# A change to a kernel

A Trainium2 kernel in raw Bass. Each change is traced through the code before it is run; then its result is given, and at the end why.

## The inputs

From the reference program:

~~~python
kernel_name = 'mk_adj_resnorm_d2_adj_r2_2d63a9'
~~~

The reference program's inputs, by name, type and shape:

~~~text
x: float32 [3327, 128]
adj: float32 [3327, 3327]
L0_gnn_W1: float32 [64, 128]
L0_gnn_W2: float32 [64, 64]
L0_gnn_W3: float32 [64, 128]
L0_gnn_U1: float32 [2, 128, 128]
L0_gnn_U2: float32 [2, 128, 128]
L0_gnn_ln_g: float32 [128]
L0_gnn_ln_b: float32 [128]
L1_gnn_gat_W: float32 [3, 128, 128]
L1_gnn_gat_a: float32 [3, 256, 1]
L1_gnn_edge_Wih: float32 [384, 128]
L1_gnn_edge_Whh: float32 [384, 128]
L1_gnn_edge_bih: float32 [384]
L1_gnn_edge_bhh: float32 [384]
L1_gnn_node_Wih: float32 [384, 128]
L1_gnn_node_Whh: float32 [384, 128]
L1_gnn_node_bih: float32 [384]
L1_gnn_node_bhh: float32 [384]
~~~

## The kernel

This version passes the check below. Parts that the changes do not touch are left out, as marked.

~~~python
from contextlib import ExitStack
import concourse.bass as bass
from concourse import mybir
F32 = mybir.dt.float32
I32 = mybir.dt.int32
BF16 = mybir.dt.bfloat16
ALU = mybir.AluOpType
ACT = mybir.ActivationFunctionType
AX = mybir.AxisListType
P = 128
NEG = -9.0e15
EPS = 1e-5
# ... lines 13 to 19 left out
SEG = (256, 64)
FINE_SEG = 16
ROUND_SEG = 128
SORTED = 48
# ... lines 24 to 27 left out
    def sb(name, shape, dt=F32):
        return ctx.enter_context(nc.sbuf_tensor(name, shape, dt))
    def ps(name, shape, dt=F32):
        return ctx.enter_context(nc.psum_tensor(name, shape, dt))
    def sem(name):
        return ctx.enter_context(nc.semaphore(name))
# ... lines 34 to 45 left out
def load_flag(eng, w, flag, regs):
    for q in range(4):
        eng.reg_load(regs[q], w["flag_int"][32 * q:32 * q + 1, 0:1])
# ... lines 49 to 56 stand in the diff
    while side ** 3 < times:
        side += 1
    with eng.If(eng.snap(flag) > least):
        with eng.Fori(0, side):
# ... lines 61 to 73 left out
        self.width = width
        self.scalars = sb("scalars", [P, len(self.NAMES), 2])
        n_fine = -(-width // FINE_SEG)
        self.fine = sb("cand", [P, n_fine, 8])
        self.cand = [self.fine[:, k * (n_fine // 2):(k + 1) * (n_fine // 2), :] for k in range(2)]
# ... lines 79 to 93 left out
        self.work = sb("work", [P, width + 8])
# ... lines 95 to 114 left out
        def tops(k):
            return self.cand[k][:, 0:n_seg, :].rearrange("p a b -> p (a b)")
# ... lines 117 to 127 left out
    def begin(self, eng, tiles=2):
# ... lines 129 to 132 left out
        both, one = self.both, self.one
        last, tau = self.sorted[:, :, SORTED - 1], self.sorted[:, :, SORTED]
        tops = [self.sorted[:, k, 0:SORTED] for k in range(2)]
# ... lines 136 to 165 left out
        width = cand[0].shape[1]
# ... lines 167 to 175 left out
        step = FIRST_STEP
# ... lines 177 to 229 left out
    def end(self, eng, both_ways, tiles=2, spills=False):
# ... lines 231 to 286 left out
        cand = self.round_cand[:, :, :].rearrange("p a b -> p (a b)")
        work, spare = self.work[:, 0:self.width], self.work[:, 0:n_seg * 8]
# ... lines 289 to 305 left out
        step = FIRST_STEP
# ... lines 307 to 382 left out
        eng.match_replace(out=self.work[:, :], in_to_replace=self.hits[:, k, 8 * n:8 * n + 8], in_values=src,
                          imm_value=BIG_E)
    def drop_ties(self, eng, k):
        eng.match_replace(out=self.work[:, ::-1], in_to_replace=self.drops[:, k, :], in_values=self.work[:, ::-1],
                          imm_value=-1.0)
# ... lines 388 to 391 left out
    def select(self, eng, k, e_pad, kind, flag, regs, both_ways, found=False):
# ... lines 393 to 450 left out
def layer0(nc, d, dims, H, ident):
    N, NP, T = dims
    PAIRS = T // 2
    CH = 512
    SEGS = [-(-NP // g) for g in SEG]
# ... lines 456 to 469 stand in the diff
        adj = [sb(f"adj{i}", [P, NP]) for i in range(2)]
# ... lines 471 to 483 stand in the diff
        inv_sums = sb("inv_sums", [P, T])
# ... lines 485 to 491 stand in the diff
        accR, taken, accA = rows_bank[:, 0:P + 1], taken_bank[:, 0:P + 1], small_bank[:, 3 * P:4 * P]
        xz = ps("xz", [P, 4, P])
        xt, zp = xz[:, 0:2, :], xz[:, 2:4, :]
        flagT = small_bank[0:1, 0:2 * P].rearrange("p (k n) -> p k n", k=2)
        slots = small_bank[:, 2 * P:2 * P + 4]
        place_banks = lg + tr
# ... lines 498 to 507 stand in the diff
        qs_ready, qs_free = sem("l0_qs_ready"), sem("l0_qs_free")
        lg_ready, lg_free = sem("l0_lg_ready"), sem("l0_lg_free")
# ... lines 510 to 518 left out
        zA_ready, zsA_ready = sem("l0_zA_ready"), sem("l0_zsA_ready")
        addedA = sem("l0_addedA")
# ... lines 521 to 525 left out
        taken_h1_ready, taken_q_made = sem("l0_taken_h1_ready"), sem("l0_taken_q_made")
        taken_q_ready = sem("l0_taken_q_ready")
# ... lines 528 to 531 left out
# ... lines 532 to 538 stand in the diff
            return (p + step * PAIRS) * 2 + slot
        def over_pairs(eng, pair, tail=1):
            with eng.Fori(0, (PAIRS - tail) // 2) as pp:
# ... lines 542 to 547 stand in the diff
        def units_of(p, hop):
            if at(p, TURN):
# ... lines 550 to 553 left out
# ... lines 554 to 581 stand in the diff
                            eng.wait_ge(adj_free, seq(hop, q, k) + 1)
                            eng.dma_start(adj[k][:, :], d["adjT"][bass.ds((q * 2 + k) * P, P), :]).then_inc(adj_loaded[k], 16)
                eng.wait_ge(addedA, 2 * PAIRS)
                eng.wait_ge(addedR, UNITS)
            @block.gpsimd
# ... lines 587 to 613 stand in the diff
                        eng.sem_inc(addedA, 1)
# ... lines 615 to 625 left out
                    def add_rows(u, hop):
                        q = u - hop * PAIRS
                        eng.wait_ge(zsR_ready, u + 1)
                        eng.tensor_tensor(H[:, bass.ds(q * 2, 2), :], H[:, bass.ds(q * 2, 2), :], zsR[:, :, :], ALU.add)
                        eng.drain()
                        eng.sem_inc(addedR, 1)
                    def pair(p, b, rest):
# ... lines 633 to 638 stand in the diff
                        eng.wait_ge(w_ready, seq(step, p, 0))
# ... lines 640 to 661 left out
                    def make_grid():
                        eng.memset(upto, 0.0)
# ... lines 664 to 669 stand in the diff
                        eng.affine_select(out=upto, in_=upto, compare_op=ALU.is_gt, fill=1.0, base=0,
# ... lines 671 to 681 stand in the diff
# ... lines 682 to 684 left out
            def _(eng):
# ... lines 686 to 714 stand in the diff
                    def rows(u, hop):
                        xf = XR[0] if hop == 0 else XR[2]
                        for k in range(2):
# ... lines 718 to 722 left out
                            for j in range(T):
                                mm = eng.matmul(accR[:, :], adj[k][:, j * P:(j + 1) * P], xf[:, j, :],
# ... lines 725 to 747 left out
                    def make_grid():
                        eng.wait_ge(grid_ready, 1)
                        eng.matmul(small_bank[:, 0:P], ones, upto, start=True, stop=True)
                        eng.matmul(small_bank[:, P:P + 1], upto, ones[:, 0:1], start=True, stop=True)\
                           .then_inc(grid_made, 1)
                        eng.wait_ge(grid_copied, 1)
                        eng.matmul(taken, hot[0], XR[0][:, 0, :], start=True, stop=False)
                    def take_rows(p):
                        eng.wait_ge(slots_ready, p + 1)
                        for k in range(2):
                            mm = eng.matmul(taken, hot[k],
# ... lines 759 to 761 left out
                    def project_taken():
                        eng.wait_ge(taken_copied, 1)
                        eng.wait_ge(zsA_ready, turn_of(step, PAIRS - 1) + 1)
                        eng.wait_ge(zsR_ready, LATE[0][0])
                        eng.transpose(xt[:, 0, :], taken_rows[:, 0:P], ident[:, :]).then_inc(taken_turned, 1)
# ... lines 767 to 773 stand in the diff
                        eng.wait_ge(xTA_ready, turn_of(step, PAIRS) + 1)
                        eng.matmul(zp[:, 0, :], xT[:, 0, :], UT[:, 1, step, :], start=True, stop=True).then_inc(zA_ready, 1)
                    def place_taken():
                        eng.wait_ge(home_ready, 1)
                        eng.wait_ge(lg_free, 2 + chunk(step, PAIRS, 0, NC - 1) + 1)
# ... lines 779 to 813 left out
                    def attend(p, b, k):
                        for c in range(NC + 1):
                            attend_part(p, b, k, c)
                    def turn_attended(p):
                        eng.wait_ge(rowA_ready, seq(step, p, 1) + 2)
                        eng.wait_ge(zsA_ready, turn_of(step, p) + 1)
                        for k in range(2):
                            mm = eng.transpose(xt[:, k, :], rowA[k][:, :], ident[:, :])
                        mm.then_inc(xtA_ready, 1)
                    def update(p):
                        eng.wait_ge(xTA_ready, turn_of(step, p) + 1)
# ... lines 825 to 854 stand in the diff
                            turn_rows(u, s)
                            update_rows(u, hop)
                    def pair_with_rows(p, b, rest, hop, next_hop):
# ... lines 858 to 880 left out
                    def late_rows():
                        rows(LATE[0][0], 1)
                        rows(LATE[1][0], 1)
                        eng.wait_ge(zsA_ready, turn_of(step, PAIRS - 1) + 2)
                        update_all_rows(LATE[0:1], 1)
# ... lines 886 to 908 stand in the diff
                        turn_flags(0)
# ... lines 910 to 916 stand in the diff
            def _(eng):
                eng.sem_inc(lg_free, 2)
                eng.sem_inc(rowA_ready, 1)
# ... lines 920 to 936 stand in the diff
                    def exps(p, b, k):
                        eng.wait_ge(negmax_ready, seq(step, p, k) + 1)
                        eng.activation(e[b][k][:, 0:N], e[b][k][:, 0:N], ACT.Exp, bias=negmax[k],
                                       accum_out=total[k])
                    def exp_tops(p):
                        eng.wait_ge(tops_ready, turn_of(step, p) + 1)
                        if at(p, PAIRS):
                            tops = find.fine[:, :, :].rearrange("p a b -> p (a b)")
                            eng.activation(tops, tops, ACT.Exp, bias=negmax[0])
                        for k in range(0 if at(p, PAIRS) else 2):
                            tops = (find.sorted[:, k, :] if step == 0 else
                                    find.cand[k][:, 0:SEGS[1], :].rearrange("p a b -> p (a b)"))
                            eng.activation(tops, tops, ACT.Exp, bias=negmax[k])
                        eng.drain()
                        eng.sem_inc(e_ready, 1)
# ... lines 952 to 986 left out
                    def copy_attended(p, b, k):
                        for c in range(NC):
                            copy_weights(p, k, c)
                        copy_row(p, b, k)
                    def copy_turned_attended(p):
                        eng.wait_ge(xtA_ready, turn_of(step, p) + 1)
                        eng.activation(xT[:, :, :], xt, ACT.Copy).then_inc(xTA_ready, 1)
                    def copy_update(p):
# ... lines 995 to 1002 stand in the diff
                            copy_weights(p, 0, c)
                        copy_row(p, b, 0)
                        for c in range(NC):
                            copy_weights(p, 1, c)
                            if rest and c == 2:
                                exps(p + 1, 1 - b, 1)
                            if rest and c == 3:
# ... lines 1010 to 1021 stand in the diff
                    def copy_taken():
                        eng.wait_ge(taken_ready, PAIRS)
                        eng.activation(taken_rows, taken, ACT.Copy).then_inc(taken_copied, 1)
                        eng.wait_ge(taken_turned, 1)
                        eng.activation(taken_T, xt[:, 0, :], ACT.Copy).then_inc(taken_T_ready, 1)
                        eng.wait_ge(taken_h1_made, 1)
# ... lines 1028 to 1034 stand in the diff
                            copy_update_rows(u)
                    def exps_of(p, b):
                        exps(p, b, 0)
                        exps(p, b, 1)
                        exp_tops(p)
# ... lines 1040 to 1051 stand in the diff
                            copy_logits(p + 2, b, 0)
                            copy_logits(p + 2, b, 1)
                        if rest:
# ... lines 1055 to 1071 left out
                    def copy_updated_taken():
                        eng.wait_ge(xtA_ready, turn_of(step, PAIRS) + 1)
# ... lines 1074 to 1119 stand in the diff
                        eng.tensor_scalar(negmax[k], rowmax[k], -1.0, None, ALU.mult).then_inc(negmax_ready, 1)
# ... lines 1121 to 1150 left out
                        eng.tensor_tensor(find.both("slot"), slots[:, 0:2], spilled, ALU.mult)
# ... lines 1152 to 1155 left out
                            eng.tensor_scalar(hot[k], slot_no, find.one("slot", k), None, ALU.is_equal)
# ... lines 1157 to 1164 left out
                    def select(p, b, k):
                        find.select(eng, k, e[b][k][:, :], kinds[k], flag, regs, step == 1,
                                    found=step == 1 and not at(p, PAIRS))
                        if step == 1:
                            eng.tensor_tensor(kept[k], kept[k], find.one("blank" if at(p, PAIRS) else "spilled", k),
                                              ALU.add)
                            eng.drain()
                        eng.reciprocal(inv_kept[b][k], kept[k]).then_inc(w_ready, 1)
# ... lines 1173 to 1177 left out
                    def pair(p, b, rest):
                        search(p)
                        read_flags(p)
                        select(p, b, 0)
                        if rest:
                            tops(p + 1, 1 - b, 0)
                        select(p, b, 1)
                        if rest:
                            tops(p + 1, 1 - b, 1)
                            give_tops()
# ... lines 1188 to 1219 left out
                        eng.sem_inc(home_ready, 1)
# ... lines 1221 to 1227 stand in the diff
                        eng.tensor_scalar(negmax[0], rowmax[0], -1.0, None, ALU.mult).then_inc(negmax_ready, 1)
# ... lines 1229 to 1240 left out
                        eng.wait_ge(flagT_ready, turn_of(step, PAIRS) + 1)
# ... lines 1242 to 1248 stand in the diff
                            eng.wait_ge(placed, c + 1)
# ... lines 1250 to 1257 stand in the diff
                    else:
                        number_rows()
                        over_pairs_with_rows(eng, pair_with_rows, ahead=0)
                        taken_batch()
def normalize_and_sum(nc, d, dims, H, ident, diag, epm, negs):
    N, NP, T = dims
# ... lines 1264 to 1266 left out
    NC = -(-T // 4)
    with ExitStack() as ctx:
        sb, ps, sem = scope(nc, ctx)
# ... lines 1270 to 1282 left out
        WT = sb("gat_WT_s", [P, HEADS, P])
# ... lines 1284 to 1299 left out
        loaded, stored = sem("g_loaded"), sem("g_stored")
# ... lines 1301 to 1371 left out
                def project():
                    eng.wait_ge(hT_ready, NC)
                    eng.wait_ge(v_ready, 1)
                    for j in range(T):
                        mm = eng.matmul(yp[:, j, :], hT[:, j * P:(j + 1) * P],
                                        V[:, :, :].rearrange("p a b -> p (a b)"), start=True, stop=True)
                    mm.then_inc(y_summed, 1)
# ... lines 1379 to 1514 left out
def attention(nc, d, dims, H, ident, epm, negs):
    N, NP, T = dims
    HEADS = 3
    PAIRS = T // 2
    NC = -(-NP // 512)
    PER_PAIR = 2 * HEADS * NC
    BANKS = 6
    RING = 6
    LEAD = BANKS - 1
    order = [(k, h) for k in range(2) for h in range(HEADS)]
    with ExitStack() as ctx:
        sb, ps, sem = scope(nc, ctx)
# ... lines 1527 to 1532 left out
        W = sb("gat_W_s", [P, HEADS, P])
# ... lines 1534 to 1548 left out
        loaded = sem("a_loaded")
# ... lines 1550 to 1571 left out
        def seq(p, n):
            return p * 2 * HEADS + n
        def chunk(p, g):
            return p * PER_PAIR + g
        def over_pairs(eng, pair):
            pair(0, True, False)
            with eng.Fori(1, PAIRS - 1) as p:
                pair(p, False, False)
            pair(PAIRS - 1, False, True)
# ... lines 1581 to 1654 left out
                def project(p, n):
                    k, h = order[n]
                    if h == HEADS - 1:
                        t = p * 2 + k
                        eng.wait_ge(rowsT_ready, seq(p, n) + 1)
                        eng.wait_ge(sup_copied, t)
                        for g in range(HEADS):
                            mm = eng.matmul(sup, W[:, g, :], rowsT[:, g, :],
                                            start=(g == 0), stop=(g == HEADS - 1))
                        mm.then_inc(sup_ready, 1)
# ... lines 1665 to 1720 left out
                def pair(p, first, last):
                    for n in range(len(order)):
                        before = None if first and n == 0 else (p, n - 1) if n else (p - 1, len(order) - 1)
                        if before is not None:
                            copy_rows(*before)
                        if n + 2 < len(order) or not last:
                            exp(p, n + 2)
                        if before is not None:
                            copy_turned(*before)
# ... lines 1730 to 1800 left out
                def pair(p, first, last):
                    for n in range(len(order)):
                        if n + 2 < len(order) or not last:
                            logits(p, n + 2, first and n == 0)
                        inverse(p, n)
                        weigh(p, n, first)
# ... lines 1807 to 1809 left out
def gates_and_output(nc, d, dims, H, ident, diag):
    N, NP, T = dims
    CH = 512
    NC = -(-NP // CH)
    UNITS = 2 * NC
    with ExitStack() as ctx:
        sb, ps, sem = scope(nc, ctx)
        hT = sb("o_hT", [P, NP])
        support = [sb(f"o_support{g}", [P, NP]) for g in range(2)]
        OT = sb("o_OT", [P, NP])
# ... lines 1820 to 1844 left out
        def cols(c):
            return slice(c * CH, c * CH + width(c))
# ... lines 1847 to 1990 left out
def program(nc, d, dims):
    N, NP, T = dims
    with ExitStack() as ctx:
        sb, ps, sem = scope(nc, ctx)
        H = sb("H", [P, T, P])
# ... lines 1996 to 2003 left out
def kernel(x, adj, L0_gnn_W1, L0_gnn_W2, L0_gnn_W3, L0_gnn_U1, L0_gnn_U2, L0_gnn_ln_g, L0_gnn_ln_b,
# ... lines 2005 to 2010 left out
    N, D = x.shape
    T = -(-N // P)
    T += T % 2
    NP = T * P
# ... lines 2015 to 2043 left out
~~~

## The check

Each version is built for the chip and then run in the instruction-level simulator with its race detector on. The run must end, and the outputs must be finite and agree with the reference within bounds. A version can fail by a data race, a semaphore race, a deadlock, NaN or inf, wrong values, a read of memory that it has not written, or a refusal by the build. The simulator fills memory that was never written with NaN and refuses most reads of bytes that still belong to an earlier tile.

## Change 1, to the kernel above

~~~diff
--- before.py
+++ after.py
@@ -49,8 +49,8 @@
     eng.reg_alu(flag, regs[0], regs[1], ALU.max)
     eng.reg_alu(flag, flag, regs[2], ALU.max)
     eng.reg_alu(flag, flag, regs[3], ALU.max)
-def segment_tops(eng, src, width, cand, seg):
-    for n in range(-(-width // seg)):
+def segment_tops(eng, src, width, cand, seg, begun=0):
+    for n in range(begun, -(-width // seg)):
         eng.max(cand[:, n, :], src[:, n * seg:min((n + 1) * seg, width)])
 def while_over(eng, flag, least, times, body):
     side = 1
@@ -456,14 +456,15 @@
     NC = -(-NP // CH)
     DA = d["W2T"].shape[0]
     PROJ = 3 * NC
-    STEP_CH = PROJ + T * NC
+    FIRST_PROJ = NC + 2
+    WHOLE = NC - 1
     UNITS = 2 * PAIRS
     TURN = PAIRS // 2
     def cols(c, end=NP):
         return slice(c * CH, min((c + 1) * CH, end))
     with ExitStack() as ctx:
         sb, ps, sem = scope(nc, ctx)
-        qT = sb("qT", [DA, NP])
+        qT = sb("qT", [P, NP])
         kT = sb("kT", [P, NP])
         XT = sb("XT", [P, NP])
         XR = [sb(f"XR{i}", [P, T, P + 1]) for i in range(3)]
@@ -471,13 +472,14 @@
         e = [[sb(f"e{b}{k}", [P, NP + 8]) for k in range(2)] for b in range(2)]
         wT = [sb(f"wT{i}", [P, CH]) for i in range(2)]
         find = Search(sb, NP)
-        h1 = find.work[0:DA, 0:NP]
+        h1 = XR[2][0:DA, :, :].rearrange("p a n -> p (a n)")[:, 0:NP]
+        half_of = (slice(0, DA), slice(DA, 2 * DA))
         rowmax, negmax, total, kept = (
             [find.one(n, k) for k in range(2)] for n in ("rowmax", "negmax", "total", "kept"))
         inv_kept = [[find.one(f"inv_kept{b}", k) for k in range(2)] for b in range(2)]
         W1T = sb("W1T", [P, DA])
-        W2T = sb("W2T", [DA, DA])
-        W3T = sb("W3T", [P, DA])
+        W2T = sb("W2T", [DA, 2 * DA])
+        W3T = sb("W3T", [P, 2 * DA])
         UT = sb("UT", [P, 2, 2, P])
         qs = [sb(f"qs{i}", [P, P]) for i in range(2)]
         gate, pool_gate = sb("gate", [P, 1]), sb("pool_gate", [P, 1])
@@ -485,7 +487,7 @@
         rawR = [[sb(f"rawR{s}{k}", [P, P + 1]) for k in range(2)] for s in range(2)]
         rowA = [sb(f"rowA{k}", [P, P]) for k in range(2)]
         xT = sb("xT", [P, 2, P])
-        zsR, zsA = sb("zsR", [P, 2, P]), sb("zsA", [P, 2, P])
+        zsR, zsA = XT[:, 13 * P:15 * P].rearrange("p (a n) -> p a n", a=2), sb("zsA", [P, 2, P])
         lg = [ps(f"lg{i}", [P, CH]) for i in range(2)]
         tr = [ps(f"tr{i}", [P, CH]) for i in range(2)]
         rows_bank, small_bank, taken_bank = (ps(n, [P, CH]) for n in ("accR", "small", "taken"))
@@ -498,10 +500,13 @@
         upto, ones = XT[:, 0:P], XT[:, P:2 * P]
         grid, slot_no, row_no = XT[:, 2 * P:3 * P + 1], XT[:, 2 * P:3 * P], XT[:, 3 * P:3 * P + 1]
         hot = [XT[:, (4 + k) * P:(5 + k) * P] for k in range(2)]
+        next_h = XT[0:DA, 11 * P:13 * P]
         taken_rows, taken_T, taken_h1 = XT[:, 6 * P:7 * P + 1], XT[:, 8 * P:9 * P], XT[0:DA, 9 * P:10 * P]
         row_in_tile = XT[:, 10 * P:10 * P + T]
-        home = e[1][1][:, 0:NP]
-        loaded = sem("l0_loaded")
+        home = e[0][1][:, 0:NP]
+        xt_loaded, in_loaded, rows_loaded = sem("l0_xt_loaded"), sem("l0_in_loaded"), sem("l0_rows_loaded")
+        h_made, h_copied = sem("l0_h_made"), sem("l0_h_copied")
+        kq_made, kq_copied = sem("l0_kq_made"), sem("l0_kq_copied")
         consts, zeroed = sem("l0_consts"), sem("l0_zeroed")
         adj_loaded = [sem(f"l0_adj_loaded{i}") for i in range(2)]
         adj_free = sem("l0_adj_free")
@@ -532,7 +537,6 @@
         xtR_ready, xTR_ready = sem("l0_xtR_ready"), sem("l0_xTR_ready")
         zR_ready, zsR_ready = sem("l0_zR_ready"), sem("l0_zsR_ready")
         addedR = sem("l0_addedR")
-        N_LOADS = 8
         def turn_of(step, p):
             return p + step * PAIRS
         def seq(step, p, slot):
@@ -542,6 +546,13 @@
                 pair(pp * 2, 0, tail)
                 pair(pp * 2 + 1, 1, tail)
             for p in range((PAIRS - tail) // 2 * 2, PAIRS):
+                pair(p, p % 2, PAIRS - 1 - p)
+        def first_apart(eng, pair):
+            pair(0, 0, 3)
+            with eng.Fori(0, (PAIRS - 3) // 2) as pp:
+                pair(pp * 2 + 1, 1, 3)
+                pair(pp * 2 + 2, 0, 3)
+            for p in range(PAIRS - 2, PAIRS):
                 pair(p, p % 2, PAIRS - 1 - p)
         def at(p, n):
             return isinstance(p, int) and p == n
@@ -554,28 +565,37 @@
         LATE = [(u, u % 2) for u in range(UNITS - 3, UNITS)]
         def over_pairs_with_rows(eng, pair, ahead=1):
             with eng.Fori(0, (TURN - ahead) // 2) as pp:
-                pair(pp * 2, 0, 3, 0, 0)
-                pair(pp * 2 + 1, 1, 3, 0, 0)
+                pair(pp * 2, 1, 3, 0, 0)
+                pair(pp * 2 + 1, 0, 3, 0, 0)
             for p in range((TURN - ahead) // 2 * 2, TURN + 1):
-                pair(p, p % 2, 3, 0, 1 if p == TURN else 0)
+                pair(p, (p + 1) % 2, 3, 0, 1 if p == TURN else 0)
             with eng.Fori(0, (PAIRS - TURN - 3) // 2) as pp:
-                pair(pp * 2 + TURN + 1, (TURN + 1) % 2, 3, 1, 1)
-                pair(pp * 2 + TURN + 2, TURN % 2, 3, 1, 1)
+                pair(pp * 2 + TURN + 1, TURN % 2, 3, 1, 1)
+                pair(pp * 2 + TURN + 2, (TURN + 1) % 2, 3, 1, 1)
             for p in range(TURN + 1 + (PAIRS - TURN - 3) // 2 * 2, PAIRS):
-                pair(p, p % 2, PAIRS - 1 - p, 1, None)
+                pair(p, (p + 1) % 2, PAIRS - 1 - p, 1, None)
         def chunk(step, p, slot, c):
-            return step * STEP_CH + PROJ + (p * 2 + slot) * NC + c
+            base = PROJ + step * T * NC
+            if step == 0 and (at(p, 0) or at(p, 1)):
+                base = FIRST_PROJ
+            if step == 1 and at(p, 0):
+                return base + (slot * WHOLE + c if c < WHOLE else 2 * WHOLE + slot)
+            return base + (p * 2 + slot) * NC + c
+        def bank(step, p, slot, c):
+            return chunk(step, p if isinstance(p, int) else 2, slot, c) % 2
         with nc.Block() as block:
             @block.sync
             def _(eng):
-                eng.dma_start(XR[0][:, :, 0:P], d["x_rows"]).then_inc(loaded, 16)
-                eng.dma_start(H[:, :, :], d["x_rows"]).then_inc(loaded, 16)
-                eng.dma_start(XT[:, :], d["x_t"]).then_inc(loaded, 16)
-                eng.dma_start(W1T[:, :], d["W1T"]).then_inc(loaded, 16)
-                eng.dma_start(W2T[:, :], d["W2T"]).then_inc(loaded, 16)
-                eng.dma_start(W3T[:, :], d["W3T"]).then_inc(loaded, 16)
-                eng.dma_start(UT[:, 0, :, :], d["U1T"]).then_inc(loaded, 16)
-                eng.dma_start(UT[:, 1, :, :], d["U2T"]).then_inc(loaded, 16)
+                for h in half_of:
+                    eng.dma_start(W3T[:, h], d["W3T"]).then_inc(xt_loaded, 16)
+                eng.dma_start(XT[:, :], d["x_t"]).then_inc(xt_loaded, 16)
+                eng.dma_start(W1T[:, :], d["W1T"]).then_inc(in_loaded, 16)
+                for h in half_of:
+                    eng.dma_start(W2T[:, h], d["W2T"]).then_inc(in_loaded, 16)
+                eng.dma_start(XR[0][:, :, 0:P], d["x_rows"]).then_inc(rows_loaded, 16)
+                eng.dma_start(H[:, :, :], d["x_rows"]).then_inc(rows_loaded, 16)
+                eng.dma_start(UT[:, 0, :, :], d["U1T"]).then_inc(rows_loaded, 16)
+                eng.dma_start(UT[:, 1, :, :], d["U2T"]).then_inc(rows_loaded, 16)
                 for hop in range(2):
                     with eng.Fori(0, PAIRS) as q:
                         for k in range(2):
@@ -587,27 +607,26 @@
             def _(eng):
                 eng.sem_inc(hop_done, 2)
                 eng.memset(ident[:, :], 0.0)
-                for k in (0, 2):
-                    eng.memset(XR[k][:, :, P:P + 1], 1.0)
+                eng.memset(XR[0][:, :, P:P + 1], 1.0)
                 eng.drain()
                 eng.affine_select(out=ident[:, :], in_=ident[:, :], compare_op=ALU.not_equal, fill=1.0,
                                   base=0, pattern=[[-1, P]], channel_multiplier=1)
                 eng.drain()
                 eng.sem_inc(consts, 1)
-                eng.wait_ge(loaded, 16 * N_LOADS)
+                eng.wait_ge(rows_loaded, 16 * 4)
                 for step in range(2):
-                    eng.wait_ge(lg_free, 2 + step * STEP_CH + PROJ)
+                    def give_q_of(st, p, k):
+                        eng.wait_ge(qs_free, seq(st, p, k) + 1)
+                        eng.tensor_copy(qs[k][half_of[st], :], qT[half_of[st], bass.ds((p * 2 + k) * P, P)])
+                        eng.drain()
+                        eng.sem_inc(qs_ready, 1)
                     def give_q(p, k):
-                        eng.wait_ge(qs_free, seq(step, p, k) + 1)
-                        eng.tensor_copy(qs[k][0:DA, :], qT[:, bass.ds((p * 2 + k) * P, P)])
-                        eng.drain()
-                        eng.sem_inc(qs_ready, 1)
+                        give_q_of(step, p, k)
                     def give_attended(p):
                         if step == 0:
                             eng.wait_ge(xTA_ready, turn_of(step, p) + 1)
                             for k in range(2):
                                 eng.tensor_copy(XR[1][:, bass.ds(p * 2 + k, 1), 0:P], rowA[k][:, :].unsqueeze(1))
-                            eng.tensor_copy(XT[:, bass.ds(p * 2 * P, 2 * P)], xT[:, :, :].rearrange("p a n -> p (a n)"))
                         eng.wait_ge(zsA_ready, turn_of(step, p) + 2)
                         eng.tensor_tensor(H[:, bass.ds(p * 2, 2), :], H[:, bass.ds(p * 2, 2), :], zsA[:, :, :], ALU.add)
                         eng.drain()
@@ -633,6 +652,10 @@
                         if rest >= 2:
                             give_q(p + 2, 0)
                             give_q(p + 2, 1)
+                        if at(p, PAIRS - 1):
+                            eng.wait_ge(kq_copied, 2)
+                            give_q_of(1, 0, 0)
+                            give_q_of(1, 0, 1)
                         give_attended(p)
                     def find_marks(p):
                         eng.wait_ge(flags_ready, turn_of(step, p) + 1)
@@ -664,6 +687,7 @@
                         eng.memset(ones, 1.0)
                         for k in range(2):
                             eng.memset(hot[k], 0.0)
+                        eng.memset(XR[2][:, :, P:P + 1], 1.0)
                         for t in range(T):
                             eng.memset(XR[1][:, t, P:P + 1], float(t * P))
                         eng.drain()
@@ -671,11 +695,17 @@
                                           pattern=[[-1, P]], channel_multiplier=1)
                         eng.drain()
                         eng.sem_inc(grid_ready, 1)
-                    if step == 1:
+                    if step == 0:
+                        eng.wait_ge(lg_free, 2 + FIRST_PROJ)
+                        for p in range(2):
+                            give_q(p, 0)
+                            give_q(p, 1)
+                        eng.wait_ge(lg_free, 2 + chunk(0, 2, 0, 0))
+                    else:
                         make_grid()
-                    for p in range(2):
-                        give_q(p, 0)
-                        give_q(p, 1)
+                        eng.wait_ge(kq_copied, 2 * PAIRS)
+                        give_q(1, 0)
+                        give_q(1, 1)
                     if step == 0:
                         over_pairs(eng, pair, tail=3)
                     else:
@@ -686,29 +716,31 @@
                 eng.sem_inc(adj_free, 2)
                 eng.sem_inc(qs_free, 2)
                 eng.sem_inc(wT_free, 2)
-                eng.wait_ge(loaded, 16 * N_LOADS)
-                eng.wait_ge(consts, 1)
-                eng.wait_ge(zeroed, 1)
                 for step in range(2):
                     xa = XR[0] if step == 0 else XR[1]
-                    def project(which, lhsT, rhs, c):
-                        n = step * STEP_CH + which * NC + c
+                    def project(n, lhsT, rhs):
                         eng.wait_ge(lg_free, n + 1)
                         eng.matmul(lg[n % 2][0:DA, 0:rhs.shape[1]], lhsT, rhs, start=True, stop=True)\
                            .then_inc(lg_ready, 1)
-                    def logit(p, k, c):
+                    def logit_of(st, p, k, c):
                         if c == 0 and at(p, PAIRS):
                             eng.wait_ge(taken_q_ready, 1)
                         elif c == 0:
-                            eng.wait_ge(qs_ready, seq(step, p, k) + 1)
-                        bank = chunk(step, 0, k, c) % 2
+                            eng.wait_ge(qs_ready, seq(st, p, k) + 1)
                         sl = cols(c, N)
-                        eng.wait_ge(lg_free, chunk(step, p, k, c) + 1)
-                        eng.matmul(lg[bank][:, 0:sl.stop - sl.start], qs[k][:, :], kT[:, sl],
-                                   start=True, stop=True).then_inc(lg_ready, 1)
+                        eng.wait_ge(lg_free, chunk(st, p, k, c) + 1)
+                        eng.matmul(lg[bank(st, p, k, c)][:, 0:sl.stop - sl.start], qs[k][half_of[st], :],
+                                   kT[half_of[st], sl], start=True, stop=True).then_inc(lg_ready, 1)
                         if c == NC - 1:
                             eng.drain()
                             eng.sem_inc(qs_free, 1)
+                    def logit(p, k, c):
+                        logit_of(step, p, k, c)
+                    def next_logit(p, k, c):
+                        if not at(p, PAIRS - 1):
+                            logit_of(0, p + 2, k, c)
+                        elif c < WHOLE:
+                            logit_of(1, 0, k, c)
                     def logits(p, k):
                         for c in range(NC):
                             logit(p, k, c)
@@ -767,7 +799,7 @@
                         eng.wait_ge(taken_T_ready, 1)
                         eng.matmul(zp[0:DA, 0, :], W1T[:, :], taken_T, start=True, stop=True).then_inc(taken_h1_made, 1)
                         eng.wait_ge(taken_h1_ready, 1)
-                        eng.matmul(zp[0:DA, 1, :], W2T[:, :], taken_h1, start=True, stop=True).then_inc(taken_q_made, 1)
+                        eng.matmul(zp[:, 1, :], W2T[:, :], taken_h1, start=True, stop=True).then_inc(taken_q_made, 1)
                     def update_taken():
                         eng.wait_ge(rowA_ready, seq(step, PAIRS, 0) + 2)
                         eng.transpose(xt[:, 0, :], rowA[0][:, :], ident[:, :]).then_inc(xtA_ready, 1)
@@ -825,30 +857,48 @@
                         for k in range(2):
                             mm = eng.matmul(zp[:, k, :], xT[:, k, :], UT[:, 1, step, :], start=True, stop=True)
                         mm.then_inc(zA_ready, 1)
+                    def project_h(p):
+                        eng.matmul(xz[0:DA, 0:2, :].rearrange("p a n -> p (a n)"), W1T[:, :],
+                                   xT[:, :, :].rearrange("p a n -> p (a n)"), start=True, stop=True).then_inc(h_made, 1)
+                    def project_kq(p):
+                        eng.wait_ge(zsA_ready, turn_of(step, p) + 2)
+                        eng.matmul(xz[:, 2:4, :].rearrange("p a n -> p (a n)"), W3T[:, :],
+                                   xT[:, :, :].rearrange("p a n -> p (a n)"), start=True, stop=True).then_inc(kq_made, 1)
+                        eng.wait_ge(h_copied, p + 1)
+                        eng.matmul(xz[:, 0:2, :].rearrange("p a n -> p (a n)"), W2T[:, :], next_h,
+                                   start=True, stop=True).then_inc(kq_made, 1)
                     def pair(p, b, rest):
+                        ahead = rest >= 2 or at(p, PAIRS - 1)
                         for c in range(NC - 2):
                             attend_part(p, b, 0, c)
-                        if rest >= 2:
-                            logit(p + 2, 0, 0)
-                            logit(p + 2, 0, 1)
+                            if c == 1 and not at(p, 0):
+                                project_kq(p - 1)
+                        if at(p, PAIRS - 1):
+                            eng.wait_ge(kq_copied, 2 * p)
+                        if ahead:
+                            next_logit(p, 0, 0)
+                            next_logit(p, 0, 1)
                         for c in range(NC - 2, NC + 1):
                             attend_part(p, b, 0, c)
                         attend_part(p, b, 1, 0)
                         for c in range(1, NC - 1):
                             attend_part(p, b, 1, c)
-                            if rest >= 2 and c + 1 < NC:
-                                logit(p + 2, 0, c + 1)
+                            if ahead and c + 1 < NC:
+                                next_logit(p, 0, c + 1)
                         for c in range(NC - 1, NC + 1):
                             attend_part(p, b, 1, c)
-                        if rest >= 2:
-                            logit(p + 2, 1, 0)
+                        if ahead:
+                            next_logit(p, 1, 0)
                         if rest:
                             turn_flags(p + 1)
-                        if rest >= 2:
+                        if ahead:
                             for c in range(1, NC):
-                                logit(p + 2, 1, c)
+                                next_logit(p, 1, c)
+                        if not at(p, 0):
+                            eng.wait_ge(kq_copied, 2 * p)
                         turn_attended(p)
                         update(p)
+                        project_h(p)
                     def update_all_rows(units, hop):
                         for u, s in units:
                             eng.wait_ge(zsR_ready, u)
@@ -886,23 +936,38 @@
                         rows(LATE[2][0], 1)
                         update_all_rows(LATE[1:3], 1)
                         eng.wait_ge(zsR_ready, UNITS)
-                    eng.wait_ge(addedA, step * PAIRS)
-                    for c in range(NC):
-                        project(0, W1T[:, :], XT[:, cols(c)], c)
-                    for c in range(NC):
-                        eng.wait_ge(lg_free, 2 + step * STEP_CH + c + 1)
-                        project(1, W2T[:, :], h1[:, cols(c)], c)
-                    for c in range(NC):
-                        project(2, W3T[:, :], XT[:, cols(c)], c)
-                    eng.wait_ge(lg_free, 2 + step * STEP_CH + PROJ)
-                    for p in range(2):
-                        logits(p, 0)
-                        logits(p, 1)
-                        if step == 1 and p == 0:
-                            make_grid()
+                    if step == 0:
+                        eng.wait_ge(xt_loaded, 16 * 3)
+                        for c in range(NC):
+                            project(c, W3T[:, 0:DA], XT[:, cols(c)])
+                        eng.wait_ge(in_loaded, 16 * 3)
+                        project(NC, W1T[:, :], XT[:, cols(0)])
+                        eng.wait_ge(lg_free, 2 + NC + 1)
+                        project(NC + 1, W2T[:, 0:DA], h1[:, cols(0)])
+                        eng.wait_ge(lg_free, 2 + FIRST_PROJ)
+                        for p in range(2):
+                            logits(p, 0)
+                            logits(p, 1)
+                        for c in range(1, NC):
+                            project(chunk(0, 1, 1, NC - 1) + c, W1T[:, :], XT[:, cols(c)])
+                        for c in range(1, NC):
+                            eng.wait_ge(lg_free, 2 + chunk(0, 1, 1, NC - 1) + c + 1)
+                            project(chunk(0, 1, 1, NC - 1) + NC - 1 + c, W2T[:, 0:DA], h1[:, cols(c)])
+                        eng.wait_ge(consts, 1)
+                        eng.wait_ge(zeroed, 1)
+                        eng.wait_ge(rows_loaded, 16 * 4)
+                    else:
+                        eng.wait_ge(kq_copied, 2 * PAIRS)
+                        logit(0, 0, NC - 1)
+                        logit(0, 1, NC - 1)
+                        make_grid()
+                        logits(1, 0)
+                        logits(1, 1)
+                        eng.wait_ge(addedA, PAIRS)
                     if step == 0:
                         turn_flags(0)
-                        over_pairs(eng, pair, tail=3)
+                        first_apart(eng, pair)
+                        project_kq(PAIRS - 1)
                     else:
                         for u, s in units_of(0, 0):
                             rows(u, 0)
@@ -910,7 +975,7 @@
                         over_pairs_with_rows(eng, pair_with_rows)
                         late_rows()
                         turn_flags(PAIRS)
-                        attend(PAIRS, 1, 0)
+                        attend(PAIRS, 0, 0)
                         update_taken()
                         place_taken()
             @block.scalar
@@ -920,17 +985,35 @@
                 eng.sem_inc(accR_read, 1)
                 eng.sem_inc(zsA_ready, 1)
                 for step in range(2):
-                    def project(which, dst, c):
-                        n = step * STEP_CH + which * NC + c
+                    def project(n, dst, c):
                         eng.wait_ge(lg_ready, n + 1)
                         sl = cols(c)
                         eng.activation(dst[:, sl], lg[n % 2][0:DA, 0:sl.stop - sl.start], ACT.Copy)\
                            .then_inc(lg_free, 1)
+                    def copy_logit_of(st, p, b, k, c):
+                        sl = cols(c, N)
+                        eng.wait_ge(lg_ready, chunk(st, p, k, c) + 1)
+                        eng.activation(e[b][k][:, sl], lg[bank(st, p, k, c)][:, 0:sl.stop - sl.start],
+                                       ACT.Copy).then_inc(lg_free, 1)
                     def copy_logit(p, b, k, c):
-                        sl = cols(c, N)
-                        eng.wait_ge(lg_ready, chunk(step, p, k, c) + 1)
-                        eng.activation(e[b][k][:, sl], lg[chunk(step, 0, k, c) % 2][:, 0:sl.stop - sl.start],
-                                       ACT.Copy).then_inc(lg_free, 1)
+                        copy_logit_of(step, p, b, k, c)
+                    def copy_next_logit(p, b, k, c):
+                        if not at(p, PAIRS - 1):
+                            copy_logit_of(0, p + 2, b, k, c)
+                        elif c < WHOLE:
+                            copy_logit_of(1, 0, 1, k, c)
+                    def copy_h(p):
+                        eng.wait_ge(h_made, p + 1)
+                        eng.activation(next_h, xz[0:DA, 0:2, :].rearrange("p a n -> p (a n)"), ACT.Copy)\
+                           .then_inc(h_copied, 1)
+                    def copy_kq(p):
+                        own = bass.ds(p * 2 * P, 2 * P)
+                        eng.wait_ge(kq_made, p * 2 + 1)
+                        eng.activation(kT[half_of[1], own], xz[half_of[1], 2:4, :].rearrange("p a n -> p (a n)"),
+                                       ACT.Copy).then_inc(kq_copied, 1)
+                        eng.wait_ge(kq_made, p * 2 + 2)
+                        eng.activation(qT[half_of[1], own], xz[half_of[1], 0:2, :].rearrange("p a n -> p (a n)"),
+                                       ACT.Copy).then_inc(kq_copied, 1)
                     def copy_logits(p, b, k):
                         for c in range(NC):
                             copy_logit(p, b, k, c)
@@ -995,8 +1078,11 @@
                         eng.wait_ge(zA_ready, turn_of(step, p) + 1)
                         eng.activation(zsA[:, :, :], zp, ACT.Copy).then_inc(zsA_ready, 1)
                     def pair(p, b, rest):
+                        ahead = rest >= 2 or at(p, PAIRS - 1)
                         for c in range(NC - 2):
                             copy_weights(p, 0, c)
+                            if c == 1 and not at(p, 0):
+                                copy_kq(p - 1)
                         if rest:
                             exps(p + 1, 1 - b, 0)
                         for c in range(NC - 2, NC):
@@ -1010,12 +1096,14 @@
                                 exp_tops(p + 1)
                             if c == NC - 1:
                                 copy_row(p, b, 1)
-                            if rest >= 2:
-                                copy_logit(p + 2, b, 0, c)
-                        if rest >= 2:
-                            copy_logits(p + 2, b, 1)
+                            if ahead:
+                                copy_next_logit(p, b, 0, c)
+                        if ahead:
+                            for c in range(NC):
+                                copy_next_logit(p, b, 1, c)
                         copy_turned_attended(p)
                         copy_update(p)
+                        copy_h(p)
                     def copy_grid():
                         eng.wait_ge(grid_made, 1)
                         eng.activation(grid, small_bank[:, 0:P + 1], ACT.Copy).then_inc(grid_copied, 1)
@@ -1028,7 +1116,7 @@
                         eng.activation(taken_h1, zp[0:DA, 0, :], ACT.Copy).then_inc(taken_h1_ready, 1)
                         eng.wait_ge(taken_q_made, 1)
                         eng.wait_ge(qs_free, seq(step, PAIRS, 0) + 1)
-                        eng.activation(qs[0][0:DA, :], zp[0:DA, 1, :], ACT.Copy).then_inc(taken_q_ready, 1)
+                        eng.activation(qs[0][half_of[1], :], zp[half_of[1], 1, :], ACT.Copy).then_inc(taken_q_ready, 1)
                     def copy_updated_rows(units):
                         for u, s in units:
                             copy_turned_rows(u)
@@ -1040,12 +1128,12 @@
                     def pair_with_rows(p, b, rest, hop, next_hop):
                         if at(p, PAIRS - 1):
                             copy_taken()
-                            copy_logits(PAIRS, 1, 0)
+                            copy_logits(PAIRS, 0, 0)
                         copy_attended(p, b, 0)
                         for c in range(NC):
                             copy_weights(p, 1, c)
                             if at(p, PAIRS - 1) and c == 4:
-                                exps(PAIRS, 1, 0)
+                                exps(PAIRS, 0, 0)
                                 exp_tops(PAIRS)
                         copy_row(p, b, 1)
                         if rest >= 2:
@@ -1074,46 +1162,57 @@
                         eng.activation(xT[:, 0, :], xt[:, 0, :], ACT.Copy).then_inc(xTA_ready, 1)
                         eng.wait_ge(zA_ready, turn_of(step, PAIRS) + 1)
                         eng.activation(zsA[:, 0, :], zp[:, 0, :], ACT.Copy).then_inc(zsA_ready, 1)
-                    for which, dst in enumerate((h1, qT, kT[0:DA, :])):
+                    if step == 0:
                         for c in range(NC):
-                            project(which, dst, c)
-                    for k in range(2):
-                        copy_logits(0, 0, k)
-                    if step == 1:
+                            project(c, kT[0:DA, :], c)
+                        project(NC, h1, 0)
+                        project(NC + 1, qT[0:DA, :], 0)
+                        for k in range(2):
+                            copy_logits(0, 0, k)
+                        for k in range(2):
+                            exps(0, 0, k)
+                        exp_tops(0)
+                        for k in range(2):
+                            copy_logits(1, 1, k)
+                        for c in range(1, NC):
+                            project(chunk(0, 1, 1, NC - 1) + c, h1, c)
+                        for c in range(1, NC):
+                            project(chunk(0, 1, 1, NC - 1) + NC - 1 + c, qT[0:DA, :], c)
+                    else:
+                        for k in range(2):
+                            copy_logit(0, 1, k, NC - 1)
                         copy_grid()
-                    for k in range(2):
-                        exps(0, 0, k)
-                    exp_tops(0)
-                    for k in range(2):
-                        copy_logits(1, 1, k)
+                        for k in range(2):
+                            exps(0, 1, k)
+                        exp_tops(0)
+                        for k in range(2):
+                            copy_logits(1, 0, k)
                     if step == 0:
-                        over_pairs(eng, pair, tail=3)
+                        first_apart(eng, pair)
+                        copy_kq(PAIRS - 1)
                     else:
                         copy_rows(0, 0, 0)
                         copy_rows(1, 1, 0)
-                        exps_of(1, 1)
+                        exps_of(1, 0)
                         over_pairs_with_rows(eng, pair_with_rows)
                         copy_late_rows()
-                        copy_attended(PAIRS, 1, 0)
+                        copy_attended(PAIRS, 0, 0)
                         copy_updated_taken()
             @block.vector
             def _(eng):
                 flag = eng.alloc_register("round_flag")
                 kinds = [eng.alloc_register(f"tile_flag{k}") for k in range(2)]
                 regs = [eng.alloc_register(f"group_flag{q}") for q in range(4)]
-                eng.memset(kT[DA:P, :], 0.0)
-                for k in range(2):
-                    eng.memset(qs[k][DA:P, :], 0.0)
                 find.set_constants(eng)
                 for tile in e[0] + e[1]:
                     eng.memset(tile[:, N:NP + 8], 0.0)
                 eng.drain()
                 eng.sem_inc(zeroed, 1)
                 for step in range(2):
-                    def tops(p, b, k):
+                    def tops(p, b, k, begun=0):
                         eng.wait_ge(lg_free, 2 + chunk(step, p, k, NC - 1) + 1)
                         eng.memset(gate[:, :], 0.0)
-                        segment_tops(eng, e[b][k][:, 0:N], N, find.cand[k], SEG[step])
+                        segment_tops(eng, e[b][k][:, 0:N], N, find.cand[k], SEG[step], begun)
                         eng.drain()
                         eng.tensor_reduce(rowmax[k], find.cand[k][:, 0:SEGS[step], 0], AX.X, ALU.max)
                         eng.drain()
@@ -1221,7 +1320,7 @@
                     def taken_batch():
                         eng.wait_ge(lg_free, 2 + chunk(step, PAIRS, 0, NC - 1) + 1)
                         eng.memset(gate[:, :], 0.0)
-                        segment_tops(eng, e[1][0][:, 0:N], N, find.fine, FINE_SEG)
+                        segment_tops(eng, e[0][0][:, 0:N], N, find.fine, FINE_SEG)
                         eng.drain()
                         eng.tensor_reduce(rowmax[0], find.fine[:, :, 0], AX.X, ALU.max)
                         eng.drain()
@@ -1242,7 +1341,7 @@
                         eng.tensor_reduce(find.flag_int[:, 0:1], flagT[:, 0, :], AX.X, ALU.max)
                         eng.drain()
                         eng.reg_load(kinds[0], find.flag_int[0:1, 0:1])
-                        select(PAIRS, 1, 0)
+                        select(PAIRS, 0, 0)
                         eng.wait_ge(addedA, 2 * PAIRS)
                         eng.wait_ge(addedR, UNITS)
                         for c in range(NC):
@@ -1250,8 +1349,16 @@
                             own = H[:, c * 4:min(c * 4 + 4, T), :].rearrange("p a n -> p (a n)")
                             eng.tensor_tensor(own, own, place_banks[c % 4][:, 0:own.shape[1]], ALU.add)\
                                .then_inc(placed_read, 1)
-                    tops(0, 0, 0)
-                    tops(0, 0, 1)
+                    if step == 0:
+                        tops(0, 0, 0)
+                        tops(0, 0, 1)
+                    else:
+                        ready = WHOLE * CH
+                        for k in range(2):
+                            eng.wait_ge(lg_free, 2 + chunk(1, 0, k, WHOLE - 1) + 1)
+                            segment_tops(eng, e[1][k][:, 0:ready], ready, find.cand[k], SEG[1])
+                        for k in range(2):
+                            tops(0, 1, k, begun=ready // SEG[1])
                     give_tops()
                     if step == 0:
                         over_pairs(eng, pair)
~~~

### Trace

1. Hunks in order.
 - `segment_tops` gains `begun`.
 - `STEP_CH` goes; `FIRST_PROJ = NC + 2` and `WHOLE = NC - 1` come.
 - `qT` grows to 128 partitions; `W2T` and `W3T` become two copies wide.
 - `h1` moves from `find.work` to `XR[2]`; `zsR` moves into `XT` columns 13P to 15P; `next_h` takes `XT` 11P to 13P; `home` becomes `e[0][1]`.
 - `loaded` splits into `xt_loaded`, `in_loaded` and `rows_loaded`; new semaphores are `h_made`, `h_copied`, `kq_made`, `kq_copied`.
 - `first_apart` is a new loop order; the e-buffer parity of step 1 flips; `chunk` and `bank` are rewritten.
 - GpSimd: `give_q_of`, the `XR[2]` ones column moved into `make_grid`, no XT writeback.
 - TensorE and ScalarE: step-1 k and q are projected per pair through `xz`; step-1 logits of pair 0 run inside the last pair of step 0.
 - VectorE: kT and qs memsets removed; partial tops begin early.

2. Chunk numbers. PROJ = 3NC. Step 0 uses NC projections of k, then n = NC and NC+1, so FIRST_PROJ = NC+2. Pairs 0 and 1 use NC+2 to 5NC+1. The rest of the projections run from `chunk(0,1,1,NC-1)+1` = 5NC+2 for NC-1 of them, to 6NC, then 6NC+1 to 7NC-1. Pair 2 starts at 3NC+4NC = 7NC. The count closes without a gap.

3. Pair indices in Fori. `chunk(st, p+2, ...)` with p a loop value is never 0 or 1 for p+2, so the general base is right; in `tops(p+1, ...)` the first-pair question matters. If p is symbolic, p+1 must be at least 2. TensorE and ScalarE use `first_apart`, where p=0 is an integer. VectorE still calls `over_pairs(eng, pair)`, whose first Fori gives pair(pp*2), symbolic, with pp=0: `tops(pp*2 + 1, ...)` evaluates `chunk(0, p+1, k, NC-1)` with p+1 symbolic, hence base PROJ=3NC and value 3NC+(2+k)NC+NC-1.

4. At p+1 = 1, k = 0 VectorE therefore waits for lg_free above chunk 6NC-1; k = 1 gives 7NC-1. The true chunks are 4NC+1 and 5NC+1. So the wait is later than needed, not earlier. Is it met without VectorE's later work? ScalarE copies chunks to 7NC-1 before its `first_apart`, and those need TensorE's projections and the logits of pairs 0 and 1, which wait for lg_free. Threshold 2+7NC-1+1 = 7NC+2 is exactly the total after 7NC releases. It is met in the preamble, so no cycle arises there.

5. Can ScalarE's preamble wait on VectorE? `exps(0,0,k)` waits for negmax_ready from `tops(0,0,k)`, whose chunk at integer p = 0 is NC+2+k*NC+NC-1; those copies precede. `exp_tops(0)` waits for tops_ready from `give_tops`, which follows both tops. No cycle.

6. TensorE's `next_logit` waits for qs_ready = seq+1. GpSimd gives pairs 0 and 1 after lg_free ≥ 2+FIRST_PROJ; only chunk 0 of qT exists then, columns 0 to 511, and pairs 0 and 1 use columns 0 to 4P = 512. This fits. Pair 1's give_q waits for qs_free after pair 0's logits, which TensorE issues. `eng.wait_ge(lg_free, 2 + chunk(0,2,0,0))` = 2+7NC covers all qT.

7. Bank parity. `bank` maps symbolic p to chunk(step,2,...) % 2; chunk differs by 2NC per pair, so parity holds. For step 1, base = 3NC+T*NC; T is even. Step 0 ends at 3NC+T*NC-1, contiguous. Step 1 pair 0 gives slot*WHOLE+c for whole chunks, then 2*WHOLE+slot, matching issue order (k=0 chunks, k=1 chunks, then the two last ones). Contiguous to 2NC-1.

8. Order of `next_logit` in the last pair: k=0 c=0,1, then c+1 for c=1 to NC-2, which ends at NC-1 and is skipped by `c < WHOLE`; then k=1 c=0 onward. ScalarE's copies follow the same order. With c = NC-1 skipped, qs_free increments only in the later `logit(0,k,NC-1)`. GpSimd's `give_q(1,0)` at step 1 waits for it; TensorE waits for `kq_copied` 2*PAIRS and qs_ready already given. Order closes.

9. GpSimd's last pair: `eng.wait_ge(kq_copied, 2)`, then `give_q_of(1,0,k)` waits for qs_free ≥ seq(1,0,k)+1, after all step-0 logits. It reads qT columns 0 to 2P, upper half, copied by copy_kq(0), the second increment. kq_copied is raised by one engine in order, so 2 means both of pair 0's.

10. Does TensorE's last pair wait before reading kT's upper half? `eng.wait_ge(kq_copied, 2 * p)` with p = PAIRS-1 covers pairs 0 to PAIRS-2. Whole chunks c < NC-1 cover columns to (NC-1)*512. The last pair's columns start at NP-256. Whether they lie beyond (NC-1)*512 depends on NP: NP mod 512 is 0 or 256, as T is even, so NP-256 ≥ (NC-1)*512 always. Closed. project_kq(PAIRS-2) is issued at c = 1 of the first loop, before that wait, and ScalarE does copy_kq at its c = 1; weight copies 0 and 1 precede in both orders.

11. Does the `c == 1` hook land after enough weight copies? `attend_part(p,b,0,c)` may use weights of c-1, copied by ScalarE at c-1; copy_weights(c=1) needs the transposes of c=1, issued before project_kq. No cycle there, although attend_part's body is left out.

12. xz hazards. project_h writes `xz[0:DA, 0:2]`, the bank of xt and zp, while ScalarE's copy_update reads zp (`xz[:,2:4]`). update(p) waits xTA_ready, so the xt read is done. project_h has no wait on zsA_ready: TensorE issues the zp matmuls, increments zA_ready, then project_h immediately, while ScalarE reads zp in the same bank and quadrants. Is xz one bank? [P,4,P] fp32 is 2 KiB, one bank. The Trainium skill's PSUM page says an engine pair on one bank × quadrant collides whether bytes overlap or not. ScalarE's copy starts after zA_ready, posted when the zp matmul completes; project_h starts just behind it, and its write overlaps ScalarE's read unless something orders them.

13. Does anything order them? project_h's operands: W1T and xT. Its waits: none, only `.then_inc(h_made, 1)`. In contrast project_kq begins `eng.wait_ge(zsA_ready, turn_of(step, p) + 2)`, showing the author knew of zsA. Bytes are disjoint: project_h writes columns 0 to 255, copy_update reads 256 to 511. Whether the checker judges by bytes or bank is the open question; the check lists "a PSUM bank conflict among them". In passing code, late update sequences wait for zsA before turning. Here the pair also has `update` after `turn_attended`, whose transposes wait `zsA_ready, turn+1`, that is, the previous pair's zp read done: the original guards xt writes against zp reads, in the same bank, different bytes.

14. project_kq's second matmul writes xz[:,0:2] after h_copied, while ScalarE's first copy reads `xz[half_of[1], 2:4]` after the first kq_made. The wait `h_copied, p+1` is already met from pair p's copy_h, so this matmul writes the same bank beside a ScalarE read, again with disjoint columns and no wait. A second instance of the same conflict, on the upper quadrants.

15. Other places, briefly. XT is read by projections before the loop, and `next_h` and make_grid write later; next_h by copy_h(0) follows TensorE's h_made. `h1` in XR[2] is read before rows of step 1. make_grid's XT writes at step 1 begin after GpSimd's last give_attended; next_h columns 11P to 13P are apart from 0 to 10P+T. `qs` halves start at partitions 0 and DA, both operands alike. Uninitialised kT upper half is no longer read in step 0.

16. Weighing. Slots, counts and chunks close. What remains is project_h beside copy_update and the kq pair in one bank, unordered and repeated every pair; a detector that goes by bank meets it at pair 0. A byte-level detector would pass it. The forecast is a data race in bank `xz`, with a pass as the main alternative.

Verdict before the run: it fails with a data race (chance of passing: 42 in 100).

### Result

The version failed with a data race.

~~~text
PsumBankConflict: PSUM bank conflict (core 0): Activation READ(xz) and the earlier PE WRITE(xz) both use PSUM bank 7, partitions 0-31, and nothing orders them: the earlier instruction is PE instruction #176 and engine Activation is only synchronized with PE instructions through #175.
Prior Instruction I-1442 :  PE Matmult out=[dt.float32@xz_set:[[512, 64], [1, 256]]] in=[dt.float32@xT_set:[[256, 128], [1, 256]], dt.float32@W1T_set:[[64, 128], [1, 64]]] start_tensor_calc=True stop_tensor_calc=True tile_size=(128, 64) tile_position=(0, 0)  update:S[l0_h_made]++1
Current Instruction I-6092 : ACT Activation wait:S[l0_zA_ready]>=1 out=[dt.float32@zsA_set:[[256, 128], [1, 256]]] in=[dt.float32@xz_set+256:[[512, 128], [1, 256]], 0, 1, 0] func=ActivationFunctionType.Copy  update:S[l0_zsA_ready]++1
~~~

## Trying a fix

Steps 12 and 14 found it: PE #176, I-1442, is `project_h`'s write; I-6092 is `copy_update`'s read in bank 7. `zsA_ready` must precede that write. Both `project_kq` writes likewise need waits: the first for `copy_h`, the second for `copy_kq`'s first read.

~~~diff
--- before.py
+++ after.py
@@ -859,11 +859,12 @@
                         mm.then_inc(zA_ready, 1)
                     def project_h(p):
+                        eng.wait_ge(zsA_ready, turn_of(step, p) + 2)
                         eng.matmul(xz[0:DA, 0:2, :].rearrange("p a n -> p (a n)"), W1T[:, :],
                                    xT[:, :, :].rearrange("p a n -> p (a n)"), start=True, stop=True).then_inc(h_made, 1)
                     def project_kq(p):
-                        eng.wait_ge(zsA_ready, turn_of(step, p) + 2)
+                        eng.wait_ge(h_copied, p + 1)
                         eng.matmul(xz[:, 2:4, :].rearrange("p a n -> p (a n)"), W3T[:, :],
                                    xT[:, :, :].rearrange("p a n -> p (a n)"), start=True, stop=True).then_inc(kq_made, 1)
-                        eng.wait_ge(h_copied, p + 1)
+                        eng.wait_ge(kq_copied, p * 2 + 1)
                         eng.matmul(xz[:, 0:2, :].rearrange("p a n -> p (a n)"), W2T[:, :], next_h,
                                    start=True, stop=True).then_inc(kq_made, 1)
~~~

Each added wait matches a ScalarE release already made before ScalarE needs the next matmul, so no cycle appears: `copy_update`, `copy_h`, then the first copy of `copy_kq`. The count `p * 2 + 1` excludes only the second copy, which needs the later matmul. The next pair's transposes already wait for `2 * p`. The `h_copied` wait also covers `zsA_ready`, since both come from ScalarE in order. The main remaining risk is a later fault hidden in the rewritten step 1. Chance of passing: 76 in 100.

The patched version passed the check.

The pass confirms that the three waits together close the conflict without a deadlock; no hunk was tested alone, and the patched version was not run on a chip. It is a cure: each write to `xz` that the change added now follows the ScalarE read that it could meet. It gives up the overlap of `project_h` with `copy_update` and of the second kq matmul with the `kT` copy. The printed lines show no other place to mend.

## Why change 1 failed

The deciding rule is the bank × quadrant rule of the Trainium skill's PSUM page, and the run shows that the checker applies it. Before the change, from one pair of step 0 to the next, the next write to this bank after `update(p)` was that of `turn_attended`, which waits for `zsA_ready` and so for the `zp` read.

A chip would be harmed too when the accesses overlap in time: that page measured a TensorE write against a ScalarE read in one bank × quadrant raising `PSUM_COLLISION` and corrupting reads. This kernel was not run on one.

The trace in hindsight. Step 12 decided it, naming the exact pair that the message reports.

Step 13's open doubt, "Whether the checker judges by bytes or bank", is settled by the message: by bank and partitions, not by bytes. That step also quotes the check as listing "a PSUM bank conflict among them"; the check as printed has no such words.

Step 14's second instance is real from the code but was not run alone; the patched version removes it with the `kq_copied` wait. The trace left a further instance unmentioned: after the last pair, `project_kq(PAIRS - 1)` could write `xz[:, 2:4, :]` while `copy_h` still reads, since `h_copied` was awaited only afterwards. The patched version awaits it first.

Step 9 is false in "after all step-0 logits": `qs_free` starts at 2 and k = 0 needs 2·PAIRS + 1, hence 2·PAIRS − 1 of the 2·PAIRS tiles; only k = 1 needs all.

Step 11 rested on `attend_part`, whose body is left out.

To carry over. When a matmul is added into a PSUM bank and 32-partition quadrant that another engine reads, check for each such read that the matmul waits for it, or that the semaphore releasing the reader is raised only once the last matmul writing there has completed (by that matmul, by a later one, or after an explicit drain), even where the columns are disjoint.
